# A change to a kernel

A Trainium2 kernel in Tile for eight cores. Each change is traced through the code before it is run; then its result is given, and at the end why.

## The inputs

From the reference program:

~~~python
kernel_name = 'mk_sandwich_d1_jaxref_r8_17b569'
_drawn_inputs = setup_float32
def setup_float32(seed: int=0):
    np.random.seed(seed)
    _w = jnp.asarray
    def _L0_attn_setup():
        import jax, jax.numpy as jnp
        import numpy as np
        K_FACTOR = 0.5
        key = jax.random.key(0)
        k1, k2, k3, k4 = jax.random.split(key, 4)
        B, S, H, I = (1, 256, 512, 1376)
        x = jax.random.normal(k1, (B, S, H), dtype=jnp.float32)
        w_gate = jax.random.normal(k2, (I, H), dtype=jnp.float32) * 0.02
        w_up = jax.random.normal(k3, (I, H), dtype=jnp.float32) * 0.02
        w_down = jax.random.normal(k4, (H, I), dtype=jnp.float32) * 0.02
        return {'x': x, 'w_gate': w_gate, 'w_up': w_up, 'w_down': w_down}
    _L0_attn_in = _L0_attn_setup()
    def _L0_ffn_setup():
        import jax, jax.numpy as jnp
        import numpy as np
        BLOCK = 128
        def weight_dequant(w, scale, block=BLOCK):
            O, I = w.shape
            wb = w.reshape(O // block, block, I // block, block)
            return (wb * scale[:, None, :, None]).reshape(O, I)
        key = jax.random.key(0)
        k1, k2, k3 = jax.random.split(key, 3)
        B, S, D_IN, D_OUT = (4, 256, 512, 512)
        x = jax.random.normal(k1, (B, S, D_IN), dtype=jnp.float32)
        weight = jax.random.normal(k2, (D_OUT, D_IN), dtype=jnp.float32)
        weight_scale = jax.random.uniform(k3, (D_OUT // BLOCK, D_IN // BLOCK), dtype=jnp.float32, minval=0.5, maxval=1.5)
        return {'x': x, 'weight': weight, 'weight_scale': weight_scale}
    _L0_ffn_in = _L0_ffn_setup()
    _d = {'L0_attn_x': _L0_attn_in['x'], 'L0_attn_w_gate': _L0_attn_in['w_gate'], 'L0_attn_w_up': _L0_attn_in['w_up'], 'L0_attn_w_down': _L0_attn_in['w_down'], 'L0_ffn_weight': _L0_ffn_in['weight'], 'L0_ffn_weight_scale': _L0_ffn_in['weight_scale']}
    _x0 = _d['L0_attn_x']
    _d['L0_attn_x'] = jax.random.normal(jax.random.fold_in(jax.random.key(0), 1), (1, 2048, 512), dtype=_x0.dtype)
    del _x0
    return _d
def setup_float32(seed=0):
    import zlib
    import numpy as np
    out = dict(_drawn_inputs(seed))
    spreads = {}
    factors = {}
    for name, (base, spread) in spreads.items():
        noise = np.random.default_rng([zlib.crc32(name.encode()), seed]).standard_normal(out[name].shape)
        drawn = base * np.exp(spread * noise) if base else spread * noise
        out[name] = jnp.asarray(drawn.astype(out[name].dtype))
    for name, factor in factors.items():
        out[name] = (out[name] * factor).astype(out[name].dtype)
    return out
def setup_inputs():
    return {k: jnp.asarray(v).astype(jnp.bfloat16) for k, v in setup_float32(0).items()}
~~~

## The kernel

This version passes the check below.

~~~python
from concourse import mybir
import concourse.bass as bass
from concourse.libnrt import PhysicalAddress, logical_to_physical_core_id, get_dma_mask_from_physical
from concourse.masks import make_identity
F32 = mybir.dt.float32
BF16 = mybir.dt.bfloat16
ACT = mybir.ActivationFunctionType
OP = mybir.AluOpType
H = 512
I = 1376
KEEP = 688
EPS = 1e-5
NIT = 12
CH = [(0, 512), (512, 512), (1024, 352)]
def input_shard_spec():
    return {"L0_attn_x": (None, ("core_a", "core_b", "hbm"), None)}
def kernel(tc, ins, outs):
    nc = tc.nc
    x = ins["L0_attn_x"]
    wg, wu, wd = ins["L0_attn_w_gate"], ins["L0_attn_w_up"], ins["L0_attn_w_down"]
    wf, wsc = ins["L0_ffn_weight"], ins["L0_ffn_weight_scale"]
    out = outs[0]
    with (
        tc.sbuf_pool(name="c", bufs=1) as cp,
        tc.sbuf_pool(name="t2", bufs=2) as tp,
        tc.sbuf_pool(name="st", bufs=4) as sp,
        tc.psum_pool(name="pm", bufs=6) as pm,
        tc.psum_pool(name="pt", bufs=2) as pt,
    ):
        ident = cp.tile([128, 128], BF16, name="ident")
        make_identity(nc, ident[:])
        eps = cp.tile([128, 1], F32, name="eps")
        nc.vector.memset(eps[:], EPS)
        xs = []
        for t in range(2):
            xt = cp.tile([128, H], BF16, name=f"x{t}")
            nc.sync.dma_start(out=xt[:], in_=x[0, t * 128:(t + 1) * 128, :])
            xs.append(xt)
        wgT = cp.tile([128, 4, I], BF16, name="wgT")
        for c0, cn in CH:
            nc.sync.dma_start_transpose(out=wgT[:, :, c0:c0 + cn], in_=wg[c0:c0 + cn, :])
        wuT = cp.tile([128, 4, I], BF16, name="wuT")
        for c0, cn in CH:
            nc.sync.dma_start_transpose(out=wuT[:, :, c0:c0 + cn], in_=wu[c0:c0 + cn, :])
        wdT = cp.tile([128, 11, H], BF16, name="wdT")
        nc.sync.dma_start_transpose(out=wdT[:, 0:10, :], in_=wd[:, 0:1280])
        nc.sync.dma_start_transpose(out=wdT[:, 10:11, :], in_=wd[:, 1248:1376])
        wfT = cp.tile([128, 4, H], BF16, name="wfT")
        nc.sync.dma_start_transpose(out=wfT[:, :, :], in_=wf[:, :])
        sc = cp.tile([128, 4, 4], BF16, name="sc")
        nc.gpsimd.dma_start(out=sc[:], in_=wsc[:, :].unsqueeze(0).to_broadcast([128, 4, 4]))
        wfS = cp.tile([128, 4, 4, 128], BF16, name="wfS")
        for o in range(4):
            for i in range(4):
                nc.gpsimd.tensor_scalar(
                    out=wfS[:, i, o, :], in0=wfT[:, i, o * 128:(o + 1) * 128],
                    scalar1=sc[:, o, i:i + 1], scalar2=1.0, op0=OP.mult, op1=OP.mult)
        def rstd_of(src, tag):
            st = sp.tile([128, 6], F32, name="bst")
            nc.vector.bn_stats(out=st[:], in_=src)
            mv = sp.tile([128, 2], F32, name="mv")
            nc.vector.bn_aggr(out=mv[:], in_=st[:])
            sd = sp.tile([128, 1], F32, name="sd")
            nc.scalar.activation(out=sd[:], in_=mv[:, 1:2], func=ACT.Sqrt, bias=eps[:], scale=1.0)
            rs = sp.tile([128, 1], F32, name="rs")
            nc.vector.reciprocal(out=rs[:], in_=sd[:])
            return mv, rs
        def transpose4(src, dst_fn):
            p = pt.tile([128, 4, 128], BF16, name="ptr")
            for k in range(4):
                nc.tensor.transpose(p[:, k, :], src[:, k * 128:(k + 1) * 128], ident[:])
            nc.vector.tensor_copy(dst_fn, p[:])
        xnT = cp.tile([128, 4, 256], BF16, name="xnT")
        for t in range(2):
            mv, rs = rstd_of(xs[t][:], "x")
            xn = tp.tile([128, H], BF16, name="xn")
            nc.vector.tensor_scalar(out=xn[:], in0=xs[t][:], scalar1=mv[:, 0:1], scalar2=rs[:],
                                    op0=OP.subtract, op1=OP.mult)
            transpose4(xn, xnT[:, :, t * 128:(t + 1) * 128])
        s = []
        key = []
        msum = []
        for t in range(2):
            st_ = cp.tile([128, I], F32, name=f"s{t}")
            kt = cp.tile([128, I], F32, name=f"key{t}")
            ac = cp.tile([128, 4], F32, name=f"ac{t}")
            s.append(st_)
            key.append(kt)
            msum.append(ac)
        for ci, (c0, cn) in enumerate(CH):
            for t in range(2):
                ps = pm.tile([128, 512], F32, name="mm")
                for k in range(4):
                    nc.tensor.matmul(ps[:, :cn], xnT[:, k, t * 128:(t + 1) * 128],
                                     wgT[:, k, c0:c0 + cn], start=(k == 0), stop=(k == 3))
                nc.scalar.activation(out=s[t][:, c0:c0 + cn], in_=ps[:, :cn], func=ACT.Silu)
                nc.scalar.activation(out=key[t][:, c0:c0 + cn], in_=s[t][:, c0:c0 + cn], func=ACT.Abs,
                                     accum_out=msum[t][:, ci:ci + 1])
        steps = []
        thr = []
        thrm = []
        for t in range(2):
            m = cp.tile([128, 1], F32, name=f"m{t}")
            nc.vector.reduce_sum(m[:], msum[t][:, 0:3], axis=mybir.AxisListType.X)
            sv = cp.tile([128, NIT + 1], F32, name=f"sv{t}")
            for k in range(NIT + 1):
                nc.vector.tensor_scalar(out=sv[:, k:k + 1], in0=m[:], scalar1=1.0 / (I * 2.0 ** k), scalar2=None, op0=OP.mult)
            steps.append(sv)
            thr.append(sv[:, 0:1])
        junkd = cp.tile([128, I], BF16, name="junkd")
        junka = cp.tile([128, I], BF16, name="junka")
        for k in range(NIT):
            for t in range(2):
                cnt = sp.tile([128, 1], F32, name=f"cnt{t}")
                if t == 0:
                    nc.vector.tensor_scalar(out=junkd[:], in0=key[t][:], scalar1=thr[t], scalar2=None,
                                            op0=OP.is_lt, op1=OP.add, accum_out=cnt[:])
                    lim = KEEP + 0.5
                else:
                    nc.scalar.activation(out=junka[:], in_=key[t][:], func=ACT.Sign, scale=-1.0,
                                         bias=thr[t], accum_out=cnt[:])
                    lim = 0.5
                lo = sp.tile([128, 1], F32, name=f"lo{t}")
                sub = steps[t][:, k:k + 1] if k == NIT - 1 else steps[t][:, k + 1:k + 2]
                nc.vector.tensor_sub(lo[:], thr[t], sub)
                u = sp.tile([128, 1], F32, name=f"u{t}")
                nc.vector.tensor_scalar(out=u[:], in0=cnt[:], scalar1=lim, scalar2=steps[t][:, k:k + 1],
                                        op0=OP.is_lt, op1=OP.mult)
                nt = sp.tile([128, 1], F32, name=f"thr{t}")
                nc.vector.tensor_add(nt[:], lo[:], u[:])
                thr[t] = nt[:]
        every = cp.tile([128, 8, 2, H], BF16, name="every")
        nc.gpsimd.memset(every[:], 0.0)
        ys = []
        for t in range(2):
            sm = tp.tile([128, I], F32, name="sm")
            nc.vector.scalar_tensor_tensor(out=sm[:], in0=key[t][:], scalar=thr[t], in1=s[t][:],
                                           op0=OP.is_ge, op1=OP.mult)
            hb = tp.tile([128, I], BF16, name="hb")
            for c0, cn in CH:
                ps = pm.tile([128, 512], F32, name="mm")
                for k in range(4):
                    nc.tensor.matmul(ps[:, :cn], xnT[:, k, t * 128:(t + 1) * 128],
                                     wuT[:, k, c0:c0 + cn], start=(k == 0), stop=(k == 3))
                nc.vector.tensor_mul(hb[:, c0:c0 + cn], sm[:, c0:c0 + cn], ps[:, :cn])
            hT = tp.tile([128, 11, 128], BF16, name="hT")
            for g in range(0, 11, 4):
                n = min(4, 11 - g)
                p = pt.tile([128, 4, 128], BF16, name="ptr")
                for j in range(n):
                    b = g + j
                    lo_, w_ = (b * 128, 128) if b < 10 else (1248, 128)
                    nc.tensor.transpose(p[:, j, :], hb[:, lo_:lo_ + w_], ident[:])
                if g + n == 11:
                    nc.scalar.copy(hT[:, g:g + n - 1, :], p[:, :n - 1, :])
                    nc.vector.memset(hT[0:32, 10, :], 0.0)
                    nc.scalar.copy(hT[32:64, 10, :], p[32:64, n - 1, :])
                    nc.scalar.copy(hT[64:128, 10, :], p[64:128, n - 1, :])
                else:
                    nc.scalar.copy(hT[:, g:g + n, :], p[:, :n, :])
            ps = pm.tile([128, 512], F32, name="mm")
            for k in range(11):
                nc.tensor.matmul(ps[:], hT[:, k, :], wdT[:, k, :], start=(k == 0), stop=(k == 10))
            mv, rs = rstd_of(ps[:], "d")
            z = tp.tile([128, H], F32, name="z")
            nc.vector.tensor_scalar(out=z[:], in0=ps[:], scalar1=mv[:, 0:1], scalar2=rs[:],
                                    op0=OP.subtract, op1=OP.mult)
            x1 = tp.tile([128, H], F32, name="x1")
            nc.vector.tensor_add(x1[:], z[:], xs[t][:])
            mv, rs = rstd_of(x1[:], "x1")
            xn = tp.tile([128, H], BF16, name="xn")
            nc.vector.tensor_scalar(out=xn[:], in0=x1[:], scalar1=mv[:, 0:1], scalar2=rs[:],
                                    op0=OP.subtract, op1=OP.mult)
            x1T = tp.tile([128, 4, 128], BF16, name="x1T")
            transpose4(xn, x1T[:])
            ps = pm.tile([128, 512], F32, name="mm")
            for k in range(4):
                nc.tensor.matmul(ps[:], x1T[:, k, :], wfS[:, k, :, :], start=(k == 0), stop=(k == 3))
            mv, rs = rstd_of(ps[:], "f")
            z = tp.tile([128, H], F32, name="z")
            nc.vector.tensor_scalar(out=z[:], in0=ps[:], scalar1=mv[:, 0:1], scalar2=rs[:],
                                    op0=OP.subtract, op1=OP.mult)
            y = cp.tile([128, H], BF16, name=f"y{t}")
            nc.vector.tensor_add(y[:], z[:], x1[:])
            ys.append(y)
        nc.sync.dma_start(out=out[0, 0:256, :].rearrange("(t p) f -> p t f", p=128)[:, 0, :], in_=ys[0][:])
        nc.sync.dma_start(out=out[0, 0:256, :].rearrange("(t p) f -> p t f", p=128)[:, 1, :], in_=ys[1][:])
        with tc.collective(replica_groups=[list(range(8))], shared_outs=[every[:]], sems=1) as cc:
            (recv,) = cc.sems
            for arm in tc.SwitchCoreId([mybir.EngineType.Pool]):
                rank = arm.logical % 8
                base = arm.logical - rank
                masks = {}
                for r in range(8):
                    dst = logical_to_physical_core_id(base, arm.node_id_4)
                    src = logical_to_physical_core_id(base + r, arm.node_id_4)
                    masks[r] = get_dma_mask_from_physical(src, dst)
                if rank:
                    pa = PhysicalAddress.from_phys(dst, node_id=arm.node_id_4)
                    for t in range(2):
                        cc.remote_dma(every[:, rank, t, :], ys[t][:], remote_sem=recv, pid=pa.pnc,
                                      routing_id=pa.rid, dma_engine_mask=masks[rank])
                else:
                    cc.wait_entry_barrier(synchronizes=[])
                    cc.wait_inc(recv, sum(2 * masks[r].bit_count() for r in range(1, 8)), acquire=[every[:]])
        ov = out[0, :, :].rearrange("(r t p) f -> r p t f", p=128, t=2)
        for r in range(1, 8):
            nc.sync.dma_start(out=ov[r], in_=every[:, r, :, :])
~~~

## The check

Each version is built for the chip and then run in the instruction-level simulator with its race detector on. The run must end, and the outputs must be finite and agree with the reference within bounds. A version can fail by a data race, a semaphore race, a deadlock, NaN or inf, wrong values, a read of memory that it has not written, or a refusal by the build. The simulator fills memory that was never written with NaN and refuses most reads of bytes that still belong to an earlier tile. Tile gives a tile its slot at its first write; tiles of one tag take their slots in the order in which the code first writes them, while other ready work may be reordered; a deadlock over slots is found when the kernel is built. The race detector takes semaphore waits and drains, with what follows from them, as order. Queue order serves between TensorE's matmuls and transposes, except in the row-tile case below; on another engine it does not order a compute instruction's write after an earlier compute instruction's read, whatever the distance. It also counts as data races, when nothing orders them, two engines on one PSUM bank and 32-partition quadrant, reads included; two matmuls from different row tiles of one tiling mode into one bank and quadrant; and two Pool instructions in which different Q7 cores both read or both write the same 16 partitions, the cores being counted from each operand's start partition. A wait on an engine's compute instruction covers its earlier compute instructions. Most reads of SBUF or PSUM bytes last written under another tensor's name are refused, padding included.

## Change 1, to the kernel above

~~~diff
--- before.py
+++ after.py
@@ -4,14 +4,17 @@
 from concourse.masks import make_identity
 F32 = mybir.dt.float32
 BF16 = mybir.dt.bfloat16
+F16 = mybir.dt.float16
 ACT = mybir.ActivationFunctionType
 OP = mybir.AluOpType
+ENG = mybir.EngineType
 H = 512
 I = 1376
 KEEP = 688
 EPS = 1e-5
-NIT = 12
+NIT = 10
 CH = [(0, 512), (512, 512), (1024, 352)]
+FW = 86
 def input_shard_spec():
     return {"L0_attn_x": (None, ("core_a", "core_b", "hbm"), None)}
 def kernel(tc, ins, outs):
@@ -24,17 +27,20 @@
         tc.sbuf_pool(name="c", bufs=1) as cp,
         tc.sbuf_pool(name="t2", bufs=2) as tp,
         tc.sbuf_pool(name="st", bufs=4) as sp,
-        tc.psum_pool(name="pm", bufs=6) as pm,
+        tc.psum_pool(name="pm", bufs=4) as pm,
         tc.psum_pool(name="pt", bufs=2) as pt,
+        tc.psum_pool(name="pf", bufs=1) as pf,
     ):
-        ident = cp.tile([128, 128], BF16, name="ident")
-        make_identity(nc, ident[:])
+        warm = cp.tile([128, 512], BF16, name="warm")
+        nc.vector.memset(warm[:], 0.0)
+        scr = cp.tile([128, 1], F32, name="scr")
+        nc.scalar.activation(out=scr[:], in_=warm[:, 0:1], func=ACT.Sqrt)
         eps = cp.tile([128, 1], F32, name="eps")
         nc.vector.memset(eps[:], EPS)
         xs = []
         for t in range(2):
             xt = cp.tile([128, H], BF16, name=f"x{t}")
-            nc.sync.dma_start(out=xt[:], in_=x[0, t * 128:(t + 1) * 128, :])
+            nc.scalar.dma_start(out=xt[:], in_=x[0, t * 128:(t + 1) * 128, :])
             xs.append(xt)
         wgT = cp.tile([128, 4, I], BF16, name="wgT")
         for c0, cn in CH:
@@ -47,162 +53,193 @@
         nc.sync.dma_start_transpose(out=wdT[:, 10:11, :], in_=wd[:, 1248:1376])
         wfT = cp.tile([128, 4, H], BF16, name="wfT")
         nc.sync.dma_start_transpose(out=wfT[:, :, :], in_=wf[:, :])
+        ident = cp.tile([128, 128], BF16, name="ident")
+        make_identity(nc, ident[:])
+        ident16 = cp.tile([128, 128], F16, name="ident16")
+        nc.gpsimd.tensor_copy(ident16[:], ident[:])
         sc = cp.tile([128, 4, 4], BF16, name="sc")
         nc.gpsimd.dma_start(out=sc[:], in_=wsc[:, :].unsqueeze(0).to_broadcast([128, 4, 4]))
+        every = [cp.tile([128, 8, H], BF16, name=f"every{t}") for t in range(2)]
+        for t in range(2):
+            nc.gpsimd.memset(every[t][:].bitcast(F32), 0.0)
+        for _ in range(10):
+            ps = pm.tile([128, 512], F32, name="mm")
+            nc.tensor.matmul(ps[:], warm[:, 0:128], warm[:], start=True, stop=True)
+        def stats(src):
+            st = sp.tile([128, 6], F32, name="bst")
+            nc.vector.bn_stats(out=st[:], in_=src)
+            mv = sp.tile([128, 2], F32, name="mv")
+            nc.vector.bn_aggr(out=mv[:], in_=st[:])
+            rs = sp.tile([128, 1], F32, name="rs")
+            sd = sp.tile([128, 1], F32, name="sd")
+            nc.scalar.activation(out=sd[:], in_=mv[:, 1:2], func=ACT.Sqrt, bias=eps[:], scale=1.0)
+            nc.vector.reciprocal(out=rs[:], in_=sd[:])
+            return mv, rs
+        def normed(src):
+            mv, rs = stats(src)
+            xn = tp.tile([128, H], F16, name="xn")
+            nc.vector.tensor_scalar(out=xn[:], in0=src, scalar1=mv[:, 0:1], scalar2=rs[:],
+                                    op0=OP.subtract, op1=OP.mult)
+            return xn
+        def transpose4(src, dst, copy):
+            p = pt.tile([128, 4, 128], F16, name="ptr")
+            for k in range(4):
+                nc.tensor.transpose(p[:, k, :], src[:, k * 128:(k + 1) * 128], ident16[:])
+            copy(dst, p[:])
+        xnT = []
+        for t in range(2):
+            xT = cp.tile([128, 4, 128], F16, name=f"xnT{t}")
+            transpose4(normed(xs[t][:]), xT[:], nc.scalar.copy)
+            xnT.append(xT)
+        nc.scalar.activation(out=scr[:], in_=xnT[1][:, 0, 0:1], func=ACT.Silu)
+        s = [cp.tile([128, I], F32, name=f"s{t}") for t in range(2)]
+        key = [cp.tile([128, I], F16, name=f"key{t}") for t in range(2)]
+        msum = [cp.tile([128, 4], F32, name=f"ac{t}") for t in range(2)]
+        mask = [cp.tile([128, I], BF16, name=f"mask{t}") for t in range(2)]
+        for ci, (c0, cn) in enumerate(CH):
+            for t in range(2):
+                ps = pm.tile([128, 512], F32, name="mm")
+                for k in range(4):
+                    nc.tensor.matmul(ps[:, :cn], xnT[t][:, k, :], wgT[:, k, c0:c0 + cn],
+                                     start=(k == 0), stop=(k == 3))
+                nc.scalar.activation(out=s[t][:, c0:c0 + cn], in_=ps[:, :cn], func=ACT.Silu)
+                nc.vector.tensor_reduce(out=msum[t][:, ci:ci + 1], in_=s[t][:, c0:c0 + cn], axis=mybir.AxisListType.X,
+                                        op=OP.add, apply_absolute_value=True)
+        for t in range(2):
+            m = sp.tile([128, 1], F32, name=f"m{t}")
+            nc.vector.tensor_add(m[:], msum[t][:, 0:1], msum[t][:, 1:2])
+            m2 = sp.tile([128, 1], F32, name=f"mm{t}")
+            nc.vector.tensor_scalar(out=m2[:], in0=m[:], scalar1=msum[t][:, 2:3], scalar2=1e-30,
+                                    op0=OP.add, op1=OP.max)
+            r = sp.tile([128, 1], F32, name=f"r{t}")
+            nc.vector.reciprocal(out=r[:], in_=m2[:])
+            r2 = sp.tile([128, 1], F32, name=f"rr{t}")
+            nc.vector.tensor_scalar(out=r2[:], in0=r[:], scalar1=float(I), scalar2=None, op0=OP.mult)
+            if t == 0:
+                nc.vector.tensor_scalar(out=key[t][:], in0=s[t][:], scalar1=r2[:], scalar2=None, op0=OP.mult)
+                ki = key[t][:].bitcast(mybir.dt.int16)
+                nc.vector.tensor_scalar(out=ki, in0=ki, scalar1=0x7fff, scalar2=None, op0=OP.bitwise_and)
+            else:
+                nc.scalar.activation(out=key[t][:], in_=s[t][:], func=ACT.Abs, scale=r2[:])
+        rho = [None, None]
+        HALF = I // 2
+        pcs = [cp.tile([128, I], BF16, name=f"p{t}") for t in range(2)]
+        upjobs = [(t, ci) for ci in range(3) for t in range(2)]
+        upps = {}
+        def up_mm(j):
+            t, ci = upjobs[j]
+            c0, cn = CH[ci]
+            ps = pm.tile([128, 512], F32, name="mm")
+            for k in range(4):
+                nc.tensor.matmul(ps[:, :cn], xnT[t][:, k, :], wuT[:, k, c0:c0 + cn],
+                                 start=(k == 0), stop=(k == 3))
+            ub = tp.tile([128, 512], BF16, name="ub")
+            nc.scalar.copy(ub[:, :cn], ps[:, :cn])
+            nc.gpsimd.tensor_mul(pcs[t][:, c0:c0 + cn], s[t][:, c0:c0 + cn], ub[:, :cn])
+        for k in range(NIT):
+            for t in range(2):
+                fold = pf.tile([128, FW], F32, name=f"fold{t}")
+                n = I // FW
+                for h in range(2):
+                    nc.vector.tensor_scalar(
+                        out=mask[t][:, h * HALF:(h + 1) * HALF], in0=key[t][:, h * HALF:(h + 1) * HALF],
+                        scalar1=2.0 ** (k - 1), scalar2=0.5 if k == 0 else rho[t][:],
+                        op0=OP.mult, op1=OP.is_lt)
+                    for j in range(h * n // 2, (h + 1) * n // 2):
+                        nc.tensor.matmul(fold[:], ident[:], mask[t][:, j * FW:(j + 1) * FW],
+                                         start=(j == 0), stop=(j == n - 1))
+                base = sp.tile([128, 1], F32, name=f"base{t}")
+                if k == 0:
+                    nc.vector.memset(base[:], 0.5)
+                else:
+                    nc.vector.tensor_scalar(out=base[:], in0=rho[t][:], scalar1=2.0, scalar2=-0.5,
+                                            op0=OP.mult, op1=OP.add)
+                cnt = sp.tile([128, 1], F32, name=f"cnt{t}")
+                jk = sp.tile([128, FW], BF16, name=f"jk{t}")
+                if t == 0:
+                    nc.vector.tensor_scalar(out=jk[:], in0=fold[:], scalar1=0.0, scalar2=None,
+                                            op0=OP.add, op1=OP.add, accum_out=cnt[:])
+                else:
+                    nc.scalar.activation(out=jk[:], in_=fold[:], func=ACT.Copy, accum_out=cnt[:])
+                nr = sp.tile([128, 1], F32, name=f"rho{t}")
+                nc.vector.scalar_tensor_tensor(out=nr[:], in0=cnt[:], scalar=KEEP + 0.5, in1=base[:],
+                                               op0=OP.is_lt, op1=OP.add)
+                rho[t] = nr
+            if k < 6:
+                up_mm(k)
+        nc.scalar.activation(out=scr[:], in_=key[1][:, 0:1], func=ACT.Sqrt)
         wfS = cp.tile([128, 4, 4, 128], BF16, name="wfS")
         for o in range(4):
             for i in range(4):
                 nc.gpsimd.tensor_scalar(
                     out=wfS[:, i, o, :], in0=wfT[:, i, o * 128:(o + 1) * 128],
                     scalar1=sc[:, o, i:i + 1], scalar2=1.0, op0=OP.mult, op1=OP.mult)
-        def rstd_of(src, tag):
-            st = sp.tile([128, 6], F32, name="bst")
-            nc.vector.bn_stats(out=st[:], in_=src)
-            mv = sp.tile([128, 2], F32, name="mv")
-            nc.vector.bn_aggr(out=mv[:], in_=st[:])
-            sd = sp.tile([128, 1], F32, name="sd")
-            nc.scalar.activation(out=sd[:], in_=mv[:, 1:2], func=ACT.Sqrt, bias=eps[:], scale=1.0)
-            rs = sp.tile([128, 1], F32, name="rs")
-            nc.vector.reciprocal(out=rs[:], in_=sd[:])
-            return mv, rs
-        def transpose4(src, dst_fn):
-            p = pt.tile([128, 4, 128], BF16, name="ptr")
-            for k in range(4):
-                nc.tensor.transpose(p[:, k, :], src[:, k * 128:(k + 1) * 128], ident[:])
-            nc.vector.tensor_copy(dst_fn, p[:])
-        xnT = cp.tile([128, 4, 256], BF16, name="xnT")
-        for t in range(2):
-            mv, rs = rstd_of(xs[t][:], "x")
-            xn = tp.tile([128, H], BF16, name="xn")
-            nc.vector.tensor_scalar(out=xn[:], in0=xs[t][:], scalar1=mv[:, 0:1], scalar2=rs[:],
-                                    op0=OP.subtract, op1=OP.mult)
-            transpose4(xn, xnT[:, :, t * 128:(t + 1) * 128])
-        s = []
-        key = []
-        msum = []
-        for t in range(2):
-            st_ = cp.tile([128, I], F32, name=f"s{t}")
-            kt = cp.tile([128, I], F32, name=f"key{t}")
-            ac = cp.tile([128, 4], F32, name=f"ac{t}")
-            s.append(st_)
-            key.append(kt)
-            msum.append(ac)
-        for ci, (c0, cn) in enumerate(CH):
-            for t in range(2):
-                ps = pm.tile([128, 512], F32, name="mm")
-                for k in range(4):
-                    nc.tensor.matmul(ps[:, :cn], xnT[:, k, t * 128:(t + 1) * 128],
-                                     wgT[:, k, c0:c0 + cn], start=(k == 0), stop=(k == 3))
-                nc.scalar.activation(out=s[t][:, c0:c0 + cn], in_=ps[:, :cn], func=ACT.Silu)
-                nc.scalar.activation(out=key[t][:, c0:c0 + cn], in_=s[t][:, c0:c0 + cn], func=ACT.Abs,
-                                     accum_out=msum[t][:, ci:ci + 1])
-        steps = []
-        thr = []
-        thrm = []
-        for t in range(2):
-            m = cp.tile([128, 1], F32, name=f"m{t}")
-            nc.vector.reduce_sum(m[:], msum[t][:, 0:3], axis=mybir.AxisListType.X)
-            sv = cp.tile([128, NIT + 1], F32, name=f"sv{t}")
-            for k in range(NIT + 1):
-                nc.vector.tensor_scalar(out=sv[:, k:k + 1], in0=m[:], scalar1=1.0 / (I * 2.0 ** k), scalar2=None, op0=OP.mult)
-            steps.append(sv)
-            thr.append(sv[:, 0:1])
-        junkd = cp.tile([128, I], BF16, name="junkd")
-        junka = cp.tile([128, I], BF16, name="junka")
-        for k in range(NIT):
-            for t in range(2):
-                cnt = sp.tile([128, 1], F32, name=f"cnt{t}")
-                if t == 0:
-                    nc.vector.tensor_scalar(out=junkd[:], in0=key[t][:], scalar1=thr[t], scalar2=None,
-                                            op0=OP.is_lt, op1=OP.add, accum_out=cnt[:])
-                    lim = KEEP + 0.5
-                else:
-                    nc.scalar.activation(out=junka[:], in_=key[t][:], func=ACT.Sign, scale=-1.0,
-                                         bias=thr[t], accum_out=cnt[:])
-                    lim = 0.5
-                lo = sp.tile([128, 1], F32, name=f"lo{t}")
-                sub = steps[t][:, k:k + 1] if k == NIT - 1 else steps[t][:, k + 1:k + 2]
-                nc.vector.tensor_sub(lo[:], thr[t], sub)
-                u = sp.tile([128, 1], F32, name=f"u{t}")
-                nc.vector.tensor_scalar(out=u[:], in0=cnt[:], scalar1=lim, scalar2=steps[t][:, k:k + 1],
-                                        op0=OP.is_lt, op1=OP.mult)
-                nt = sp.tile([128, 1], F32, name=f"thr{t}")
-                nc.vector.tensor_add(nt[:], lo[:], u[:])
-                thr[t] = nt[:]
-        every = cp.tile([128, 8, 2, H], BF16, name="every")
-        nc.gpsimd.memset(every[:], 0.0)
         ys = []
         for t in range(2):
-            sm = tp.tile([128, I], F32, name="sm")
-            nc.vector.scalar_tensor_tensor(out=sm[:], in0=key[t][:], scalar=thr[t], in1=s[t][:],
-                                           op0=OP.is_ge, op1=OP.mult)
             hb = tp.tile([128, I], BF16, name="hb")
-            for c0, cn in CH:
-                ps = pm.tile([128, 512], F32, name="mm")
-                for k in range(4):
-                    nc.tensor.matmul(ps[:, :cn], xnT[:, k, t * 128:(t + 1) * 128],
-                                     wuT[:, k, c0:c0 + cn], start=(k == 0), stop=(k == 3))
-                nc.vector.tensor_mul(hb[:, c0:c0 + cn], sm[:, c0:c0 + cn], ps[:, :cn])
             hT = tp.tile([128, 11, 128], BF16, name="hT")
-            for g in range(0, 11, 4):
-                n = min(4, 11 - g)
+            for g, (c0, cn) in enumerate(CH):
+                nc.vector.tensor_scalar(out=mask[t][:, c0:c0 + cn], in0=key[t][:, c0:c0 + cn],
+                                        scalar1=2.0 ** (NIT - 1), scalar2=rho[t][:],
+                                        op0=OP.mult, op1=OP.is_ge)
+                nc.vector.tensor_mul(hb[:, c0:c0 + cn], mask[t][:, c0:c0 + cn], pcs[t][:, c0:c0 + cn])
+                n = min(4, 11 - g * 4)
                 p = pt.tile([128, 4, 128], BF16, name="ptr")
                 for j in range(n):
-                    b = g + j
-                    lo_, w_ = (b * 128, 128) if b < 10 else (1248, 128)
-                    nc.tensor.transpose(p[:, j, :], hb[:, lo_:lo_ + w_], ident[:])
-                if g + n == 11:
-                    nc.scalar.copy(hT[:, g:g + n - 1, :], p[:, :n - 1, :])
-                    nc.vector.memset(hT[0:32, 10, :], 0.0)
-                    nc.scalar.copy(hT[32:64, 10, :], p[32:64, n - 1, :])
-                    nc.scalar.copy(hT[64:128, 10, :], p[64:128, n - 1, :])
+                    b = g * 4 + j
+                    lo_ = b * 128 if b < 10 else 1248
+                    nc.tensor.transpose(p[:, j, :], hb[:, lo_:lo_ + 128], ident[:])
+                if g == 2:
+                    nc.scalar.copy(hT[:, 8:10, :], p[:, :2, :])
+                    nc.gpsimd.memset(hT[0:32, 10, :], 0.0)
+                    nc.scalar.copy(hT[32:64, 10, :], p[32:64, 2, :])
+                    nc.scalar.copy(hT[64:128, 10, :], p[64:128, 2, :])
                 else:
-                    nc.scalar.copy(hT[:, g:g + n, :], p[:, :n, :])
+                    nc.scalar.copy(hT[:, 4 * g:4 * g + 4, :], p[:])
             ps = pm.tile([128, 512], F32, name="mm")
             for k in range(11):
                 nc.tensor.matmul(ps[:], hT[:, k, :], wdT[:, k, :], start=(k == 0), stop=(k == 10))
-            mv, rs = rstd_of(ps[:], "d")
-            z = tp.tile([128, H], F32, name="z")
-            nc.vector.tensor_scalar(out=z[:], in0=ps[:], scalar1=mv[:, 0:1], scalar2=rs[:],
-                                    op0=OP.subtract, op1=OP.mult)
+            mv, rs = stats(ps[:])
+            nm = sp.tile([128, 1], F32, name="nm")
+            nc.vector.scalar_tensor_tensor(out=nm[:], in0=mv[:, 0:1], scalar=-1.0, in1=rs[:],
+                                           op0=OP.mult, op1=OP.mult)
             x1 = tp.tile([128, H], F32, name="x1")
-            nc.vector.tensor_add(x1[:], z[:], xs[t][:])
-            mv, rs = rstd_of(x1[:], "x1")
-            xn = tp.tile([128, H], BF16, name="xn")
-            nc.vector.tensor_scalar(out=xn[:], in0=x1[:], scalar1=mv[:, 0:1], scalar2=rs[:],
-                                    op0=OP.subtract, op1=OP.mult)
-            x1T = tp.tile([128, 4, 128], BF16, name="x1T")
-            transpose4(xn, x1T[:])
+            nc.vector.scalar_tensor_tensor(out=x1[:], in0=ps[:], scalar=rs[:], in1=xs[t][:],
+                                           op0=OP.mult, op1=OP.add)
+            x1T = tp.tile([128, 4, 128], F16, name="x1T")
+            transpose4(normed(x1[:]), x1T[:], nc.scalar.copy)
             ps = pm.tile([128, 512], F32, name="mm")
             for k in range(4):
                 nc.tensor.matmul(ps[:], x1T[:, k, :], wfS[:, k, :, :], start=(k == 0), stop=(k == 3))
-            mv, rs = rstd_of(ps[:], "f")
+            mv, rs = stats(ps[:])
+            cc_ = sp.tile([128, 1], F32, name="cc")
+            nc.vector.scalar_tensor_tensor(out=cc_[:], in0=mv[:, 0:1], scalar=rs[:], in1=nm[:],
+                                           op0=OP.mult, op1=OP.subtract)
             z = tp.tile([128, H], F32, name="z")
-            nc.vector.tensor_scalar(out=z[:], in0=ps[:], scalar1=mv[:, 0:1], scalar2=rs[:],
-                                    op0=OP.subtract, op1=OP.mult)
+            nc.vector.scalar_tensor_tensor(out=z[:], in0=ps[:], scalar=rs[:], in1=x1[:],
+                                           op0=OP.mult, op1=OP.add)
             y = cp.tile([128, H], BF16, name=f"y{t}")
-            nc.vector.tensor_add(y[:], z[:], x1[:])
+            nc.vector.tensor_scalar(out=y[:], in0=z[:], scalar1=cc_[:], scalar2=None, op0=OP.subtract)
             ys.append(y)
-        nc.sync.dma_start(out=out[0, 0:256, :].rearrange("(t p) f -> p t f", p=128)[:, 0, :], in_=ys[0][:])
-        nc.sync.dma_start(out=out[0, 0:256, :].rearrange("(t p) f -> p t f", p=128)[:, 1, :], in_=ys[1][:])
-        with tc.collective(replica_groups=[list(range(8))], shared_outs=[every[:]], sems=1) as cc:
-            (recv,) = cc.sems
-            for arm in tc.SwitchCoreId([mybir.EngineType.Pool]):
-                rank = arm.logical % 8
-                base = arm.logical - rank
-                masks = {}
-                for r in range(8):
+        ov = out[0, :, :].rearrange("(r t p) f -> t p r f", p=128, t=2)
+        for t in range(2):
+            nc.sync.dma_start(out=ov[t][:, 0, :], in_=ys[t][:])
+        with tc.collective(replica_groups=[list(range(8))], shared_outs=[every[0][:], every[1][:]], sems=2) as cc:
+            for t in range(2):
+                recv = cc.sems[t]
+                for arm in tc.SwitchCoreId([ENG.Pool]):
+                    rank = arm.logical % 8
+                    base = arm.logical - rank
                     dst = logical_to_physical_core_id(base, arm.node_id_4)
-                    src = logical_to_physical_core_id(base + r, arm.node_id_4)
-                    masks[r] = get_dma_mask_from_physical(src, dst)
-                if rank:
-                    pa = PhysicalAddress.from_phys(dst, node_id=arm.node_id_4)
-                    for t in range(2):
-                        cc.remote_dma(every[:, rank, t, :], ys[t][:], remote_sem=recv, pid=pa.pnc,
+                    masks = [get_dma_mask_from_physical(logical_to_physical_core_id(base + r, arm.node_id_4), dst)
+                             for r in range(8)]
+                    if rank:
+                        pa = PhysicalAddress.from_phys(dst, node_id=arm.node_id_4)
+                        cc.remote_dma(every[t][:, rank, :], ys[t][:], remote_sem=recv, pid=pa.pnc,
                                       routing_id=pa.rid, dma_engine_mask=masks[rank])
-                else:
-                    cc.wait_entry_barrier(synchronizes=[])
-                    cc.wait_inc(recv, sum(2 * masks[r].bit_count() for r in range(1, 8)), acquire=[every[:]])
-        ov = out[0, :, :].rearrange("(r t p) f -> r p t f", p=128, t=2)
-        for r in range(1, 8):
-            nc.sync.dma_start(out=ov[r], in_=every[:, r, :, :])
+                    else:
+                        if t == 0:
+                            cc.wait_entry_barrier(synchronizes=[])
+                        cc.wait_inc(recv, sum(2 * masks[r].bit_count() for r in range(1, 8)), acquire=[every[t][:]])
+        for t in range(2):
+            nc.sync.dma_start(out=ov[t][:, 1:8, :], in_=every[t][:, 1:8, :])
~~~

### Trace

1. The hunks in order.
- Constants: `F16` and `ENG` are added, `NIT` goes from 12 to 10, and `FW = 86` is new.
- Pools: `pm` drops from 6 to 4 buffers and `pf` arrives with one.
- Start: `warm`, `scr` and a dummy Sqrt are added; the x loads move to the scalar queue; `ident` moves and `ident16` is new; `every` splits into two tiles with an early bitcast memset; ten warm matmuls are added.
- Normalisation: `normed` and `transpose4` now work in F16.
- Gate: `msum` comes from `tensor_reduce`; `key` is F16 and normalised by its mean.
- Search: masks are counted by PE folding into `fold0` and `fold1`; the up projection is interleaved through `up_mm`, `ub` and `pcs`.
- Tail: `wfS` moves down, `hb` is mask times `pcs`, and the norm algebra is refactored with `nm` and `cc_`.
- Collective: `sems=2`, two switches and one remote DMA per `t`; final stores are per `t`.

2. PSUM banks. `pm` takes 4, `pt` takes 2 under tag `ptr`, and `pf` takes 1 for `fold0` and 1 for `fold1`. The sum is 8, which is all of PSUM. The F16 and BF16 `ptr` tiles are both 1024 bytes. It fits exactly.

3. Do the warm tiles jam the `mm` tag? Ten tiles are each written once by PE and never read, so each release depends only on its own matmul. Gate tiles follow, freed by a Silu and its `tensor_reduce` chain; up tiles are freed by `nc.scalar.copy(ub[:, :cn], ps[:, :cn])`. No reader needs a later `mm` tile before it runs. No slot cycle appears.

4. First writers of the new names. `warm` is memset before use. `ident16` is copied from `ident` after `make_identity`. `scr` is only written. `every[t]` is zeroed in full: `[128, 8, 512]` BF16 viewed as F32 is `[128, 8, 256]`, under the same tensor name. `pcs` is filled by six jobs for `k` 0 to 5, covering 3 chunks times 2 tiles, before `hb` reads it. No unwritten read is found.

5. Legality. Transposes pair F16 source, F16 identity and F16 output, or BF16 throughout, so output dtype equals input dtype. Are the matmuls with F16 `xnT` and BF16 `wgT` refused? The Trainium skill does not say that two 2-byte float types may or may not be mixed, so a residual doubt stays. `ki` is int16 for `bitwise_and` on 0x7fff, and raw-bit mode is exact on 16-bit streams. GpSimd's new operands, `pcs`, `s`, `ub`, `hT[0:32]` and `ident16`, are all in SBUF. Every new `scalar_tensor_tensor` has at most one PSUM tensor input.

6. The fold arithmetic. `n = 1376 // 86 = 16`, and `HALF = 688 = 8 * 86`. For `h=0`, j runs 0 to 7 with `start` at 0; for `h=1`, j runs 8 to 15 with `stop` at 15. One group owns its bank, so no second `first_mm` clears its bits, which is the hazard the Trainium skill's PSUM page describes. Each cell holds at most 16, exact in F32 and in the BF16 `jk`.

7. The search by hand. At k=0, `key * 0.5 < 0.5` tests key below 1. If fewer than 688.5 pass, `rho = 1.5`, otherwise 0.5. At k=1 the scale is 1, so the threshold is 1.5 or 0.5. `base = 2*rho - 0.5` then moves the threshold by plus or minus 0.25. At k=9 the new `rho` belongs to scale `2**9`, and the final mask uses `2.0 ** (NIT - 1)`, also `2**9`. The final spacing is about 0.001 of the mean, which can move about one element near the boundary. The scales agree.

8. The norm algebra. `x1` omits the shift `nm = -mean*rs`; the second normalisation removes any per-row constant. The result should be `ps*rs - mean*rs + x1 + nm`. The code has `z = ps*rs + x1` and subtracts `cc_ = mean*rs - nm`. These are equal. `nm` has one tile per `t` and four buffers, so it survives until `cc_`.

9. Cross-engine PSUM. `fold0` is read by DVE and `fold1` by ACT, in different banks, and `start=(j == 0)` of the next k must wait for the release of the one slot. Mask rewrites follow PE reads of the same tile, which Tile tracks. No conflict is found.

10. Collective, before the change. Each sending rank ran `for t in range(2):` with two `cc.remote_dma(...)` calls on one `recv`. Rank 0 waited for `sum(2 * masks[r].bit_count() for r in range(1, 8))`. Let B be the sum of bit counts over ranks 1 to 7 and D the increment of one DMA per mask bit. Arrivals were 2·D·B and the wait was 2·B. D below 1 would have hung; D of 2 would have let the wait pass with half of the data outstanding, so the following reads of `every` would race. The passing version therefore fixes D at 1. This agrees with the Trainium skill's DMA page, where each participating engine posts one increment to the semaphore.

11. Collective, after the change. `recv = cc.sems[t]`, so trip t=0 uses semaphore 0 and trip t=1 uses semaphore 1. In trip t, each rank from 1 to 7 issues exactly one call, `cc.remote_dma(every[t][:, rank, :], ys[t][:], remote_sem=recv, ...)`. Arrivals on each semaphore are B. The wait is still `sum(2 * masks[r].bit_count() for r in range(1, 8))`, which is 2·B.

12. Can anything make up the other B? With 16-bit masks, for instance, 7 senders give 112 and the wait asks for 224; with one-bit masks it is 7 against 14. The mask is computed from the same source and destination as before and is passed unchanged as `masks[rank]`. The second trip signals `cc.sems[1]`, so it cannot feed semaphore 0. The transfer is the same `[128, 512]` BF16 slice as each earlier transfer, and with the mask unchanged its increment does not double. Rank 0's Pool stops at the first `cc.wait_inc`, and the stores of `every` after it never start.

13. Remaining places. `ov[t][:, 0, :]` and `ov[t][:, 1:8, :]` are `[128, 512]` and `[128, 7, 512]`, matching their sources. SBUF growth is small against the space left.

14. The forecast ranks the starved wait first: on every schedule each receive semaphore gets half of what rank 0 asks. Mixed F16 and BF16 matmul operands leave a smaller chance of an earlier refusal, and an increment of two per engine, which the passing code argues against, is the only route to a pass. A hang on rank 0 is expected.

Verdict before the run: it deadlocks (chance of passing: 8 in 100).

### Result

The version deadlocked.

~~~text
concourse.bass_interp.DeadlockException: Deadlock detected!
 Core 0 deadlocked waiting for Sem101 (collective_0_88), sem=80 is_ge 160 in instruction I-6322
 Core 0 deadlocked waiting for Sem97 (barrier_Pool_Activation_PE_DVE_SP_release), sem=0 is_ge 1 in instruction I-5385
~~~

## Trying a fix

Steps 10 to 12 found it. Core 0's Sem101 holds `sem=80` against `is_ge 160`: one DMA per semaphore delivers B = 80, while `cc.wait_inc` still announces 2·B. Splitting `recv` by `t` set it off. The announced count must lose its factor 2.

~~~diff
--- before.py
+++ after.py
@@ -241,5 +241,5 @@
                         if t == 0:
                             cc.wait_entry_barrier(synchronizes=[])
-                        cc.wait_inc(recv, sum(2 * masks[r].bit_count() for r in range(1, 8)), acquire=[every[t][:]])
+                        cc.wait_inc(recv, sum(masks[r].bit_count() for r in range(1, 8)), acquire=[every[t][:]])
         for t in range(2):
             nc.sync.dma_start(out=ov[t][:, 1:8, :], in_=every[t][:, 1:8, :])
~~~

Both receive semaphores now expect 80, exactly what the seven senders deliver, so the stores of `every[0]` and `every[1]` can start only after all their data has landed. No memory is added. The run reached the collective, so the build accepted the mixed F16 and BF16 matmuls. What the deadlock may have hidden is a late race report or a value error from ten search steps on F16 keys; both look less likely than a pass. Chance of passing: 85 in 100.

The patched version passed the check.

The run confirms that announcing 80 instead of 160 on each semaphore ends the deadlock, and that races and values pass too, though the patched version was not run on a chip. The patch cures the fault: the count now equals what arrives, and the waits on `every[0]` and `every[1]` remain. Nothing of the change is given up, since the split by `t` stays. The only `cc.wait_inc` call serves both semaphores, so no other place needs mending.

## Why change 1 failed

The rule comes from the code and the message: an announced count must not exceed the increments that arrive on that semaphore, and it must cover every one that nothing else orders before the data is used. Before the change one `recv` collected two `cc.remote_dma` calls from each sending rank, which made the factor 2 right and protected the wait.

A chip would be harmed too: nothing in the code supplies the missing increments, and the Trainium skill's page on debugging hangs names unsatisfiable semaphore waits as a cause of hangs.

The trace in hindsight. Steps 10 to 12 decided it with their counts: arrivals B against a wait of 2·B.

Step 12 is false in "Rank 0's Pool stops at the first `cc.wait_inc`": without `block_collective=True` it executes nothing, and the later accesses of `every[t]` wait. Step 3 is false in "freed by a Silu and its `tensor_reduce` chain": `tensor_reduce` reads `s[t]`, so the Silu alone frees the gate's PSUM tile. Step 7 is off by a factor of two in "The final spacing is about 0.001 of the mean": at scale `2**9` the possible values of `rho` are 1 apart, so the thresholds are 1/512, about 0.002, apart, and 0.001 is the size of the last move. Step 13 is false in "SBUF growth is small": the use of SBUF falls, since dropping `sm`, `junkd` and `junka` and halving `key` frees 22016 bytes per partition, more than `mask`, `pcs`, `ub`, `warm` and the small new tiles add.

Step 10 inferred one increment per mask bit from the passing code, and the pass of the patched version bears it out. The doubt in step 5 about F16 and BF16 matmul operands is settled for the build and simulator, since the patched version keeps them.

To carry over. When a change splits one receive semaphore into one per tile, recount for each semaphore the sends that still name it, and check that the announced total lost the same factor.
